# A change to a kernel

A Trainium2 kernel in raw Bass. Each change is traced through the code before it is run; then its result is given, and at the end why.

## The inputs

From the reference program:

~~~python
kernel_name = 'mk_seq_postln_d2_jaxref_r8_9fff14'
~~~

The reference program's inputs, by name, type and shape:

~~~text
L0_attn_q: float32 [2, 1024, 128]
L0_attn_Wq: float32 [128, 128]
L0_attn_Wk: float32 [128, 128]
L0_attn_Wv: float32 [128, 128]
L0_attn_Wo: float32 [128, 128]
L0_attn_gamma: float32 [16]
L0_ffn_gate_w: float32 [64, 128]
L0_ffn_gate_bias: float32 [64]
L0_ffn_Wg: float32 [64, 88, 128]
L0_ffn_Wu: float32 [64, 88, 128]
L0_ffn_Wd: float32 [64, 128, 88]
L0_ffn_Sg: float32 [176, 128]
L0_ffn_Su: float32 [176, 128]
L0_ffn_Sd: float32 [128, 176]
L1_attn_W_q: float32 [128, 128]
L1_attn_W_k: float32 [128, 128]
L1_attn_W_v: float32 [128, 128]
L1_attn_W_o: float32 [128, 128]
L1_attn_W_down_kv: float32 [128, 32]
L1_attn_W_up_k: float32 [32, 128]
L1_attn_W_up_v: float32 [32, 128]
L1_ffn_Wfc_s: float32 [128, 512]
L1_ffn_bfc_s: float32 [512]
L1_ffn_Wproj_s: float32 [512, 128]
L1_ffn_bproj_s: float32 [128]
L1_ffn_Wr: float32 [128, 8]
L1_ffn_Wfc: float32 [8, 128, 512]
L1_ffn_bfc: float32 [8, 512]
L1_ffn_Wproj: float32 [8, 512, 128]
L1_ffn_bproj: float32 [8, 128]
~~~

## The kernel

This version passes the check below. Parts that the changes do not touch are left out, as marked.

~~~python
from contextlib import ExitStack
import numpy as np
import concourse.bass as bass
from concourse import mybir
F32 = mybir.dt.float32
F32R = mybir.dt.float32r
BF16 = mybir.dt.bfloat16
ALU = mybir.AluOpType
ACT = mybir.ActivationFunctionType
AX = mybir.AxisListType
B, S, E = 2, 1024, 128
TOK = B * S
P = 128
H, HD = 16, 8
HQ = 4
NQUAD = H // HQ
NIT = B * NQUAD
HP = P // HQ
KB = S // P
GW = 512
NG = TOK // GW
NPART = 3
PAIRS = NPART * NPART * HD
ONES_ROW = 96
EPS = 1e-5
BF16_ONES = float(np.array([0x3F803F80], np.uint32).view(np.float32)[0])
NE0, I0 = 64, 88
NGRP, GSZ, TOPG, TOP0 = 8, 8, 4, 8
ROUTED_SCALE = 2.5
CH0 = NE0 * I0 // P
SHI = 2 * I0
CHS = -(-SHI // P)
DL = 32
DECAY = 0.01
NE1, HID = 8, 512
CH1 = HID // P
class Sems:
    def __init__(self, nc, ctx):
        self.nc, self.ctx = nc, ctx
    def __call__(self, name):
        return self.ctx.enter_context(self.nc.semaphore(name))
def wait(eng, sem, value):
    if not isinstance(value, int) or value > 0:
        eng.wait_ge(sem, value)
def sbuf(nc, ctx):
# ... lines 46 to 137 stand in the diff
def pieces(a, b, cut=GW):
    while a < b:
        e = min(b, (a // cut + 1) * cut)
        yield a, e
        a = e
def attention_l0(nc, x_dram, wv, gamma, QS, KS, QN, KN, OALL):
    NT = len(TILES0)
    RING, LAG = 3, 2
    STEPS = 1 + NT * HQ
    LOADS = (3 + 3 + 2 + 2) * 16
    assert STEPS % RING == 0
    with ExitStack() as ctx:
        sb, pb, sem = sbuf(nc, ctx), psum(nc, ctx), Sems(nc, ctx)
        QP = [sb(f"a0_QP{s}", [P, HQ, S], BF16) for s in range(2)]
        KP = [sb(f"a0_KP{s}", [P, HQ, S], BF16) for s in range(2)]
        XB = [sb(f"a0_XB{s}", [P, S], F32) for s in range(2)]
        WV = [sb(f"a0_WV{s}", [P, P], F32) for s in range(2)]
        V = [sb(f"a0_V{s}", [P, S], F32) for s in range(2)]
        PR = [sb(f"a0_PR{T}", [P, HQ, S], F32) for T in range(NT)]
        gam, ng, lo, hi = (sb(f"a0_{n}", [P, H], F32) for n in ("gam", "ng", "lo", "hi"))
        ring = [pb(f"a0_ring{r}", S) for r in range(RING)]
        OUT = pb("a0_OUT", S)
        pack_loaded = [sem(f"pack_loaded{s}") for s in range(2)]
        slot_set = [sem(f"slot_set{s}") for s in range(2)]
        gamma_loaded, gamma_ready = sem("gamma_loaded"), sem("gamma_ready")
        ring_filled, ring_read, clamped, masked, pv_done, out_read = (
            sem(n) for n in ("ring_filled", "ring_read", "clamped", "masked", "pv_done", "out_read"))
        def set_slot(eng, nc_eng, s):
            for n, (rows, value) in enumerate(((QP[s][64:96], 0.0), (QP[s][96:P], BF16_ONES),
# ... lines 167 to 171 left out
        with nc.Block() as block:
            @block.sync
            def _(sp):
                sp.dma_start(gam[:], gamma.partition_broadcast(P)).then_inc(gamma_loaded, 16)
                def load(b, q, s):
                    tok, heads = bass.ds(b * S, S), bass.ds(q * HQ, HQ)
                    got = pack_loaded[s]
                    for r in range(NPART):
                        rows = slice(r * 24, r * 24 + 24)
                        sp.dma_start(QP[s][rows], QS[heads, :, :, tok].rearrange("h i d t -> (i d) h t")).then_inc(got, 16)
                        sp.dma_start(KP[s][rows], KS[heads, r:r + 3, :, tok].rearrange("h i d t -> (i d) h t")).then_inc(got, 16)
                    sp.dma_start(QP[s][PAIRS:PAIRS + 3], QN[heads, :, tok].rearrange("h i t -> i h t")).then_inc(got, 16)
                    sp.dma_start(KP[s][ONES_ROW:ONES_ROW + 3], KN[heads, :, tok].rearrange("h i t -> i h t")).then_inc(got, 16)
                    sp.dma_start(XB[s][:], x_dram[:, tok]).then_inc(got, 16)
                    sp.dma_start(WV[s][:], wv[bass.ds(q, 1)].rearrange("a e n -> (a e) n")).then_inc(got, 16)
# ... lines 187 to 189 left out
                with sp.Fori(1, NIT // 2) as k:
                    for s in range(2):
                        sp.wait_ge(ring_read, (k * 2 + (s - 1)) * STEPS)
# ... lines 193 to 195 left out
            def _(pool):
                set_slot(pool, nc.gpsimd, 1)
                def mask(it, T, s):
                    for j in range(HQ):
                        pool.wait_ge(clamped, it * (NT * HQ) + (T * HQ + j + 1))
                        pool.nop(nofuse=True)
                        for kb, c0, n in TILES0[T]:
                            d = PR[T][:, j, c0 + n - P:c0 + n]
                            last = nc.gpsimd.affine_select(out=d, in_=d, compare_op=ALU.is_gt, fill=0.0, base=0,
                                                           pattern=[[-1, P]], channel_multiplier=1)
                        last.then_inc(masked, 1)
                with pool.Fori(0, NIT // 2) as k:
                    for s in range(2):
                        for T in range(NT):
                            mask(k * 2 + s, T, s)
            @block.tensor
            def _(pe):
                def values(it, k, s):
                    pe.wait_ge(pack_loaded[s], k * LOADS + LOADS)
                    if not isinstance(it, int) or it > 0:
                        pe.wait_ge(ring_read, it * STEPS - RING + 1)
                    for kb in range(KB):
                        last = nc.tensor.matmul(ring[0][:, kb * P:(kb + 1) * P], XB[s][:, kb * P:(kb + 1) * P],
                                                WV[s][:], start=True, stop=True)
                    last.then_inc(ring_filled, 1)
                def scores(it, T, j, s):
                    n = 1 + T * HQ + j
                    if not isinstance(it, int) or it > 0 or n >= RING:
                        pe.wait_ge(ring_read, it * STEPS + (n - RING + 1))
                    for kb, c0, w in TILES0[T]:
                        for a, b in pieces(c0, c0 + w):
                            last = nc.tensor.matmul(ring[n % RING][:, a:b], KP[s][:, j, kb * P:(kb + 1) * P],
                                                    QP[s][:, j, a - c0:b - c0], start=True, stop=True)
                    last.then_inc(ring_filled, 1)
                def weigh(it, T, s, quarter):
# ... lines 231 to 234 left out
                    done = 0
                    for kb, c0, w in TILES0[T]:
                        for a, b in pieces(0, w, GW // 2):
                            at, done = done, done + b - a
                            if at // (GW // 2) != quarter:
                                continue
                            for j in range(HQ):
                                rows = slice(j * HP, (j + 1) * HP)
                                last = nc.tensor.matmul(OUT[rows, a:b], V[s][:, kb * P + j * HP:kb * P + (j + 1) * HP],
                                                        PR[T][:, j, c0 + a:c0 + b], start=(T == 0 and a % GW == 0),
                                                        stop=(T == NT - 1), skip_group_check=True)
                    if quarter == (WIDTH0[T] - 1) // (GW // 2):
                        last.then_inc(pv_done, 1)
# ... lines 248 to 272 left out
            def _(act):
                act.wait_ge(gamma_ready, 3)
                def pair(it, b_quad, s, first):
                    act.wait_ge(ring_filled, it * STEPS + 1)
# ... lines 277 to 324 left out
def add_and_norm(nc, name, X, Y, consts, terms=None, loads=()):
    mean_of = consts["mean_of"]
    with ExitStack() as ctx:
        sb, pb, sem = sbuf(nc, ctx), psum(nc, ctx), Sems(nc, ctx)
# ... lines 329 to 333 left out
        loaded, delta, y_ready, mean, centred, squared, variance, dev, inv, done, eps_set = (
            sem(f"{name}_{n}") for n in ("loaded", "delta", "y_ready", "mean", "centred", "squared", "variance",
                                     "dev", "inv", "done", "eps_set"))
        def grp(t, g):
            return t[:, g * GW:(g + 1) * GW]
        with nc.Block() as block:
            if loads:
                @block.sync
                def _(sp):
                    for tile, src in loads:
                        sp.dma_start(tile, src).then_inc(loaded, 16)
            @block.tensor
            def _(pe):
                if terms:
                    pe.wait_ge(loaded, 16 * len(loads))
                    for g in range(NG):
                        pairs = terms(g)
                        for n, (a, b) in enumerate(pairs):
                            last = nc.tensor.matmul(first[g][:], a, b, start=(n == 0), stop=(n == len(pairs) - 1))
                        last.then_inc(delta, 1)
                for g in range(NG):
                    if terms:
                        pe.wait_ge(y_ready, g + 1)
                    nc.tensor.matmul(first[g][:], mean_of[:], grp(Y, g), start=True, stop=True).then_inc(mean, 1)
                for g in range(NG):
                    pe.wait_ge(squared, g + 1)
                    nc.tensor.matmul(var[g][:], mean_of[:], Q[g][:], start=True, stop=True).then_inc(variance, 1)
# ... lines 361 to 378 left out
            def _(act):
                act.wait_ge(eps_set, 1)
                for g in range(NG):
                    act.wait_ge(centred, g + 1)
                    nc.scalar.activation(Q[g][:], C[g][:], ACT.Square).then_inc(squared, 1)
                for g in range(NG):
                    act.wait_ge(variance, g + 1)
                    nc.scalar.activation(D[g][:], var[g][:], ACT.Sqrt, bias=eps[:]).then_inc(dev, 1)
NT_TOK = TOK // P
def route_l0(nc, X, gate_w, gate_bias, earlier, consts, GT):
    with ExitStack() as ctx:
        sb, pb, sem = sbuf(nc, ctx), psum(nc, ctx), Sems(nc, ctx)
        W = sb("r0_W", [P, NE0], F32)
# ... lines 392 to 403 left out
        loaded, logits, scored, step, turned, copied = (
            sem(f"r0_{n}") for n in ("loaded", "logits", "scored", "step", "turned", "copied"))
        with nc.Block() as block:
            @block.sync
            def _(sp):
                sp.dma_start(W[:], gate_w).then_inc(loaded, 16)
                sp.dma_start(bias[:], gate_bias.partition_broadcast(P)).then_inc(loaded, 16)
                sp.dma_start(tri[:], earlier.partition_broadcast(P)).then_inc(loaded, 16)
            @block.tensor
            def _(pe):
                pe.wait_ge(loaded, 48)
                for t in range(NT_TOK):
                    last = nc.tensor.matmul(psL[:, t * NE0:(t + 1) * NE0], X[:, t * P:(t + 1) * P], W[:],
                                            start=True, stop=True)
                last.then_inc(logits, 1)
                pe.wait_ge(copied, 2)
                for t in range(NT_TOK):
                    last = nc.tensor.transpose(psT[t // 4][:, (t % 4) * P:(t % 4 + 1) * P],
                                               rw[:, t].rearrange("p a e -> p (a e)"), consts["ident"][:])
                    if t % 4 == 3:
                        last.then_inc(turned, 1)
            @block.scalar
            def _(act):
                act.wait_ge(logits, 1)
                nc.scalar.activation(sc[:].rearrange("p t e -> p (t e)"), psL[:], ACT.Sigmoid).then_inc(scored, 1)
# ... lines 429 to 481 left out
        sb, pb, sem = sbuf(nc, ctx), psum(nc, ctx), Sems(nc, ctx)
# ... lines 483 to 504 left out
            def _(sp):
                def load(c, s):
                    sp.dma_start(RAW[s][:], w_chunks[bass.ds(c, 1)].rearrange("a p k n -> (a p) k n")).then_inc(w_loaded[s], 16)
                    sp.dma_start(SELF[s][:], sel_chunks[bass.ds(c, 1)].rearrange("a p n -> (a p) n")).then_inc(w_loaded[s], 16)
                load(0, 0)
                load(1, 1)
                with sp.Fori(1, NCH // 2) as k:
                    for s in range(2):
                        sp.wait_ge(down_done, (k * 2 + (s - 1)) * NG)
                        sp.nop(nofuse=True)
                        load(k * 2 + s, s)
            @block.gpsimd
            def _(pool):
                with pool.Fori(0, NCH // 2) as k:
                    for s in range(2):
                        pool.wait_ge(w_loaded[s], k * 32 + 32)
                        pool.nop(nofuse=True)
                        nc.gpsimd.tensor_copy(WH[s][:], RAW[s][:, 0:2, :]).then_inc(w_split[s], 1)
                        nc.gpsimd.tensor_copy(SEL[s][:], SELF[s][:]).then_inc(w_split[s], 1)
                        pool.wait_ge(w_split[s], k * 3 + 2)
                        nc.gpsimd.tensor_tensor(WL[s][:], RAW[s][:, 0:2, :], WH[s][:].bitcast(F32),
                                                ALU.subtract).then_inc(w_split[s], 1)
# ... lines 527 to 564 left out
            def _(act):
                def silu(n, g, free):
                    act.wait_ge(gate_ready, n + 1)
                    if free:
                        act.wait_ge(mul_done, n - 1)
                    nc.scalar.activation(SG[g % 2][:], psG[g % 2][:], ACT.Silu).then_inc(silu_done, 1)
                for n in range(NSH):
                    silu(n, n % NG, n >= 2)
                with act.Fori(1, NCH // 2) as k:
                    for i in range(2 * NG):
                        silu(k * (2 * NG) + i, i % NG, True)
# ... lines 576 to 602 left out
def project_l1(nc, X, weights, decays, QS, KS, LATD):
    NV = 4
    STORES = (3, 3, 5, 5)
    with ExitStack() as ctx:
        sb, pb, sem = sbuf(nc, ctx), psum(nc, ctx), Sems(nc, ctx)
        W = {n: sb(f"p1_{n}", list(w.shape), F32) for n, w in weights.items()}
        DEC = sb("p1_DEC", [P, NV, S], F32)
        kv, lat = sb("p1_kv", [P, TOK], F32), sb("p1_lat", [DL, TOK], F32)
        val, rest = sb("p1_val", [P, NV, TOK], F32), sb("p1_rest", [P, NV, TOK], F32)
        part = sb("p1_part", [P, NV, NPART, TOK], BF16)
        psQ, psKV, psL, psK = ([pb(f"p1_{n}{s}") for s in range(2)] for n in ("psQ", "psKV", "psL", "psK"))
        loaded, dec_loaded, q_ready, kv_ready, kv_read, lat_ready, lat_read, k_ready, val_done, rest_done, part1, part2, part3, stored = (
            sem(f"p1_{n}") for n in ("loaded", "dec_loaded", "q_ready", "kv_ready", "kv_read", "lat_ready", "lat_read", "k_ready",
                                     "val_done", "rest_done", "part1", "part2", "part3", "stored"))
        def grp(g):
            return slice(g * GW, (g + 1) * GW)
        with nc.Block() as block:
            @block.sync
            def _(sp):
                for n, w in weights.items():
                    sp.dma_start(W[n][:], w).then_inc(loaded, 16)
                sp.dma_start(DEC[:], decays.partition_broadcast(P)).then_inc(dec_loaded, 16)
                for g in range(NG):
                    sp.wait_ge(lat_read, g + 1)
                    sp.dma_start(LATD[:, grp(g)], lat[:, grp(g)]).then_inc(stored, 16)
                    for w in range(NV):
                        dst = (QS if w < 2 else KS)[w % 2]
                        for i, written in enumerate((part1, part2, part3)):
                            sp.wait_ge(written, g * NV + w + 1)
                            for at in range(i, STORES[w], NPART):
                                sp.dma_start(dst[:, at, :, grp(g)], part[:, w, i, grp(g)]).then_inc(stored, 16)
                sp.wait_ge(stored, NG * (1 + sum(STORES)) * 16)
# ... lines 635 to 691 left out
            def _(dve):
                dve.wait_ge(dec_loaded, 16)
                for g in range(NG):
                    pos = slice((g % 2) * GW, (g % 2 + 1) * GW)
                    for w in range(NV + 1):
                        if w < NV:
                            if w % 2 == 0:
                                dve.wait_ge(k_ready if w else q_ready, g + 1)
                            src = (psQ if w < 2 else psK)[g % 2]
                            nc.vector.tensor_tensor(val[:, w, grp(g)], src[:], DEC[:, w, pos], ALU.mult).then_inc(val_done, 1)
                        if w:
                            dve.wait_ge(part1, g * NV + w)
                            nc.vector.tensor_tensor(rest[:, w - 1, grp(g)], val[:, w - 1, grp(g)], part[:, w - 1, 0, grp(g)],
                                                    ALU.subtract).then_inc(rest_done, 1)
            @block.gpsimd
            def _(pool):
                for g in range(NG):
                    for w in range(NV):
                        pool.wait_ge(part2, g * NV + w + 1)
                        nc.gpsimd.tensor_tensor(part[:, w, 2, grp(g)], rest[:, w, grp(g)], part[:, w, 1, grp(g)],
                                                ALU.subtract).then_inc(part3, 1)
SLOTS1 = 3
def attention_l1(nc, upv, correct, ident16, QS, KS, LATD, OD):
    NT = KB + 1
    LAG = 2
    NS = NT * HQ * 2
    NM = KB * HQ * 2
    MS = NM + 4
    LOADS = (6 + 6 + 2) * 16
    assert NS % 3 == 0 and SLOTS1 * MS % 3 == 0
    with ExitStack() as ctx:
        sb, pb, sem = sbuf(nc, ctx), psum(nc, ctx), Sems(nc, ctx)
        QP = [sb(f"a1_QP{s}", [P, 2, HQ, S], BF16) for s in range(SLOTS1)]
        KP = [sb(f"a1_KP{s}", [P, 2, HQ, S], BF16) for s in range(SLOTS1)]
        LAT = [sb(f"a1_LAT{s}", [DL, S], F32) for s in range(SLOTS1)]
        WV = [sb(f"a1_WV{s}", [DL, P], F32) for s in range(SLOTS1)]
        V = [sb(f"a1_V{s}", [P, S], F32) for s in range(SLOTS1)]
# ... lines 729 to 739 left out
        OUT = pb("a1_OUT", S)
# ... lines 741 to 759 left out
        with nc.Block() as block:
            @block.sync
            def _(sp):
                def load(b, q, s):
                    tok, heads = bass.ds(b * S, S), bass.ds(q * HQ, HQ)
# ... lines 765 to 800 left out
            def _(pool):
                set_slot(pool, nc.gpsimd, 1)
                with pool.Fori(0, NIT) as it:
                    for T in range(NT):
                        for j in range(HQ):
                            pool.wait_ge(s_read, it * NS + (T * HQ + j + 1) * 2)
                            pool.nop(nofuse=True)
                            if T:
                                d = PR[T % 3][:, j, (T - 1) * P:T * P]
                                last = nc.gpsimd.affine_select(out=d, in_=d, compare_op=ALU.is_ge, fill=0.0, base=0,
                                                               pattern=[[-1, P]], channel_multiplier=1)
                            if T < KB:
                                d = PR[T % 3][:, j, T * P:(T + 1) * P]
                                last = nc.gpsimd.affine_select(out=d, in_=d, compare_op=ALU.is_gt, fill=0.0, base=0,
# ... lines 815 to 817 left out
            def _(pe):
# ... lines 819 to 821 left out
                def max_scores(it, i, s):
                    sb_, j, half = i // (2 * HQ), (i // 2) % HQ, i % 2
# ... lines 824 to 826 left out
                    for a, b, var in ((t0, split, 1), (split, t0 + GW, 0)):
                        if a < b:
                            last = nc.tensor.matmul(mring[(s * MS + i) % 3][:, a - t0:b - t0],
# ... lines 830 to 832 left out
                def turn_max(it, i, s):
                    part = i - NM
# ... lines 835 to 838 left out
                def values(it, i, s):
                    ring_free(it, i)
                    half = i - NM - 2
                    for n in range(4):
                        kb = half * 4 + n
                        last = nc.tensor.matmul(mring[(s * MS + i) % 3][:, n * P:(n + 1) * P], LAT[s][:, kb * P:(kb + 1) * P], WV[s][:],
                                                start=True, stop=True)
                    last.then_inc(m_filled, 1)
                def scores(it, T, j, half, s):
# ... lines 848 to 852 left out
                    for a, b, kb, var in score_cols(T):
                        if a // GW == half:
                            last = nc.tensor.matmul(ring[n % 3][:, a - half * GW:b - half * GW],
# ... lines 856 to 858 left out
                def weigh(it, T, s, quarter):
# ... lines 860 to 866 left out
                    for a, b, kb, var in score_cols(T):
                        a, b = max(a, q0), min(b, q1)
                        if a < b:
                            for j in range(HQ):
                                last = nc.tensor.matmul(OUT[j * HP:(j + 1) * HP, a:b],
# ... lines 872 to 874 left out
                    if quarter == 3:
                        last.then_inc(pv_done, 1)
# ... lines 877 to 923 left out
            def _(act):
                def pair(it):
                    for T in range(NT):
                        for i in range(2 * HQ):
                            n, half = T * HQ * 2 + i, i % 2
                            act.wait_ge(s_filled, it * NS + (n + 1))
                            if i == 0 and not (known(it) and T < 3):
                                act.wait_ge(pv_done, it * NT + (T - 2))
                            nc.scalar.activation(PR[T % 3][:, i // 2, half * GW:(half + 1) * GW], ring[n % 3][:],
                                                 ACT.Exp).then_inc(s_read, 1)
                pair(0)
                with act.Fori(1, NIT) as it:
                    pair(it)
            @block.vector
            def _(dve):
                def take_max(it, i, s):
                    sb_, j, half = i // (2 * HQ), (i // 2) % HQ, i % 2
                    dve.wait_ge(m_filled, it * MS + (i + 1))
                    out = half_max[:, j, sb_, half:half + 1]
                    if sb_ // 4 == half:
                        c = 384 - (sb_ % 4) * P
                        dve.nop(nofuse=True)
                        nc.vector.tensor_tensor_reduce(out=junk[:, j % 2, :], in0=mring[(s * MS + i) % 3][:], in1=COR[:, c:c + GW], scale=1.0,
                                                       scalar=-3.0e38, op0=ALU.mult, op1=ALU.max, accum_out=out).then_inc(m_read, 1)
                    else:
                        nc.vector.tensor_reduce(out, mring[(s * MS + i) % 3][:], AX.X, ALU.max).then_inc(m_read, 1)
                def finish_max(it, s):
# ... lines 951 to 954 left out
                    nc.vector.tensor_scalar(neg[:], neg[:], -1.0, None, ALU.mult).then_inc(neg_done, 1)
# ... lines 956 to 958 left out
                    nc.vector.tensor_tensor(neg_part[:, 1, :], neg[:], neg_part[:, 0, :], ALU.subtract).then_inc(neg_done, 1)
                    if not known(it) or it > 0:
                        dve.wait_ge(m_rows, it * 64)
                    for part in range(2):
                        i = NM + part
                        dve.wait_ge(m_filled, it * MS + (i + 1))
                        nc.vector.tensor_copy(MT[:, part, :], mring[(s * MS + i) % 3][0:HQ * KB, 0:P // 2].bitcast(BF16)).then_inc(m_read, 1)
                    if not known(it) or it > 2:
                        dve.wait_ge(pv_done, (it - 2) * NT)
                    for half in range(2):
                        i = NM + 2 + half
                        dve.wait_ge(m_filled, it * MS + (i + 1))
                        heads = V[s][:].rearrange("p (n c) -> p n c", c=HP)[:, half * 16:half * 16 + 16, 0:HD]
                        src = mring[(s * MS + i) % 3][:].rearrange("p (n c) -> p n c", c=HP)[:, :, 0:HD]
                        nc.vector.tensor_copy(heads, src).then_inc(m_read, 1)
# ... lines 974 to 988 left out
                    nc.vector.memset(V[s][:], 0.0).then_inc(v_set, 1)
                dve.wait_ge(v_set, SLOTS1)
                for s in range(SLOTS1):
                    ones = V[s][:].rearrange("p (n c) -> p n c", c=HP)[:, :, HD:HD + 1]
                    nc.vector.memset(ones, 1.0).then_inc(v_set, 1)
                dve.wait_ge(v_set, 2 * SLOTS1)
                set_slot(dve, nc.vector, 2)
                dve.wait_ge(cor_loaded, 32)
                for i in range(NM):
                    take_max(0, i, 0)
                finish_max(0, 0)
                pair(0, 0, True, False)
                with dve.Fori(0, 2) as k:
                    for r in range(SLOTS1):
                        pair(k * 3 + (r + 1), (r + 1) % SLOTS1, False, False)
                pair(NIT - 1, (NIT - 1) % SLOTS1, False, True)
                copy_out(NIT - 1)
def normalise(nc, OD, OALL, den_pick, consts):
# ... lines 1007 to 1051 stand in the diff
    with ExitStack() as ctx:
        sb, pb, sem = sbuf(nc, ctx), psum(nc, ctx), Sems(nc, ctx)
        W = sb("r1_W", [P, NE1], F32)
        tri = sb("r1_tri", [P, NE1, NE1], F32)
        lg, pr = sb("r1_lg", [P, NT_TOK, NE1], F32), sb("r1_pr", [P, NT_TOK, NE1], F32)
        sm = sb("r1_sm", [P, NT_TOK], F32)
        t1, t2 = (sb(f"r1_{n}", [P, NT_TOK, NE1, NE1], F32) for n in ("t1", "t2"))
        gates = sb("r1_gates", [P, NT_TOK, 2, G1], F32)
        psL = pb("r1_psL")
        psT = [pb(f"r1_psT{g}") for g in range(NG)]
        loaded, logits, shifted, exped, step, copied, turned = (
            sem(f"r1_{n}") for n in ("loaded", "logits", "shifted", "exped", "step", "copied", "turned"))
        with nc.Block() as block:
            @block.sync
            def _(sp):
                sp.dma_start(W[:], wr).then_inc(loaded, 16)
                sp.dma_start(tri[:], earlier.partition_broadcast(P)).then_inc(loaded, 16)
            @block.tensor
            def _(pe):
                pe.wait_ge(loaded, 32)
                for t in range(NT_TOK):
                    last = nc.tensor.matmul(psL[:, t * NE1:(t + 1) * NE1], X[:, t * P:(t + 1) * P], W[:], start=True, stop=True)
                last.then_inc(logits, 1)
                pe.wait_ge(copied, 2)
                for t in range(NT_TOK):
                    last = nc.tensor.transpose(psT[t // 4][0:2 * G1, (t % 4) * P:(t % 4 + 1) * P],
                                               gates[:, t].rearrange("p a e -> p (a e)"), consts["ident"][:])
                    if t % 4 == 3:
                        last.then_inc(turned, 1)
            @block.scalar
            def _(act):
                act.wait_ge(shifted, 1)
                nc.scalar.activation(pr[:], lg[:], ACT.Exp).then_inc(exped, 1)
            @block.vector
            def _(dve):
# ... lines 1087 to 1092 left out
                wide = lambda t: t.unsqueeze(2).to_broadcast([P, NT_TOK, NE1])
# ... lines 1094 to 1096 left out
                dve.wait_ge(loaded, 32)
# ... lines 1098 to 1100 left out
                v.tensor_tensor(lg[:], psl, wide(sm[:]), ALU.subtract).then_inc(shifted, 1)
# ... lines 1102 to 1116 left out
                for a in range(2):
                    v.tensor_tensor(gates[:, :, a, 0:NE1], pr[:], wide(sm[:]), ALU.mult).then_inc(copied, 1)
# ... lines 1119 to 1123 left out
def experts_l1(nc, X, Y, GT, w_experts, sel_experts, bias_fc, bias_proj):
    NX = NE1 + 1
    SE = NG * CH1
    with ExitStack() as ctx:
        sb, pb, sem = sbuf(nc, ctx), psum(nc, ctx), Sems(nc, ctx)
# ... lines 1129 to 1141 left out
        x_split, bias_loaded = sem("x_split"), sem("bias_loaded")
        w_loaded = [sem(f"w_loaded{s}") for s in range(2)]
        w_split = [sem(f"w_split{s}") for s in range(2)]
        hid_ready, gate_ready, gelu_done, h_ready, down_done, y_done = (
            sem(n) for n in ("hid_ready", "gate_ready", "gelu_done", "h_ready", "down_done", "y_done"))
        with nc.Block() as block:
            @block.sync
            def _(sp):
                def load(e, s):
                    sp.dma_start(RAW[s][:], w_experts[bass.ds(e, 1)].rearrange("a p k n -> (a p) k n")).then_inc(w_loaded[s], 16)
                    sp.dma_start(SELF[s][:], sel_experts[bass.ds(e, 1)].rearrange("a p n -> (a p) n")).then_inc(w_loaded[s], 16)
# ... lines 1153 to 1164 left out
            def _(pool):
                def split(count, s):
                    pool.wait_ge(w_loaded[s], count * 32 + 32)
                    pool.nop(nofuse=True)
                    nc.gpsimd.tensor_copy(WH[s][:], RAW[s][:, 0, :]).then_inc(w_split[s], 1)
                    nc.gpsimd.tensor_copy(SEL[s][:], SELF[s][:]).then_inc(w_split[s], 1)
                    pool.wait_ge(w_split[s], count * 3 + 2)
                    nc.gpsimd.tensor_tensor(WL[s][:], RAW[s][:, 0, :], WH[s][:].bitcast(F32), ALU.subtract).then_inc(w_split[s], 1)
                split(0, 0)
                with pool.Fori(0, NX // 2) as k:
                    split(k, 1)
                    split(k + 1, 0)
# ... lines 1177 to 1212 left out
            def _(act):
                act.wait_ge(bias_loaded, 32)
                def gelu(e, i, free):
# ... lines 1216 to 1220 left out
                    nc.scalar.activation(GL[i % 2][:], psF[i % 2][:], ACT.Gelu_apprx_tanh,
                                         bias=BF[:, bass.ds(e * CH1 + i % CH1, 1)]).then_inc(gelu_done, 1)
# ... lines 1223 to 1228 left out
            def _(dve):
                nc.vector.tensor_copy(XH[:], X[:]).then_inc(x_split, 1)
                dve.wait_ge(x_split, 1)
                nc.vector.tensor_tensor(XL[:], X[:], XH[:].bitcast(F32), ALU.subtract).then_inc(x_split, 1)
                def hidden(e, i, free):
# ... lines 1234 to 1239 left out
                    nc.vector.tensor_tensor(HT[i % 2][:], GL[i % 2][:], psR[(i // CH1) % 2][:], ALU.mult).then_inc(h_ready, 1)
# ... lines 1241 to 1250 left out
def build(nc, a, out):
# ... lines 1252 to 1259 left out
    with ExitStack() as ctx:
        sb = sbuf(nc, ctx)
        X = sb("X", [P, TOK], F32)
        mean_of, ident = sb("mean_of", [P, P], F32), sb("ident", [P, P], F32)
        consts = dict(mean_of=mean_of, ident=ident)
        loaded, stored = Sems(nc, ctx)("x_loaded"), Sems(nc, ctx)("out_stored_all")
        with nc.Block() as block:
            @block.sync
            def _(sp):
                for tile, src in ((X, a["xT"]), (mean_of, a["mean_of"]), (ident, a["ident"])):
                    sp.dma_start(tile[:], src).then_inc(loaded, 16)
                sp.wait_ge(loaded, 48)
        def output_terms(quads, OALL):
            def terms(g):
                b, half = g // 2, g % 2
# ... lines 1275 to 1277 left out
        with ExitStack() as part:
            OALL = sbuf(nc, part)("OALL0", [P, NIT, S], F32)
# ... lines 1280 to 1289 left out
        with ExitStack() as part:
            OALL = sbuf(nc, part)("OALL1", [P, NIT, S], F32)
            normalise(nc, o1, OALL, a["den_pick"], consts)
            Y, WO = sbuf(nc, part)("Y_a1", [P, TOK], F32), sbuf(nc, part)("WO1", [P, NQUAD, P], F32)
            add_and_norm(nc, "n1a", X, Y, consts, output_terms(WO, OALL), ((WO[:], a["wo1"].rearrange("q p n -> p q n")),))
        with ExitStack() as part:
            Y, GT = sbuf(nc, part)("Y_m1", [P, TOK], F32), sbuf(nc, part)("GT1", [2 * G1, TOK], F32R)
            route_l1(nc, X, a["wr"], a["earlier"], consts, GT)
            experts_l1(nc, X, Y, GT, a["w_experts"], a["sel_experts"], a["bias_fc"], a["bias_proj"])
            add_and_norm(nc, "n1m", X, Y, consts)
        with nc.Block() as block:
            @block.sync
            def _(sp):
                sp.dma_start(out, X[:]).then_inc(stored, 16)
                sp.wait_ge(stored, 16)
def kernel(**inputs):
# ... lines 1306 to 1308 left out
    w = {n: np.asarray(v) for n, v in inputs.items()}
    def by_quad(m):
        o = np.zeros((NQUAD, m.shape[0], HQ, HP), m.dtype)
        o[..., :HD] = m.reshape(m.shape[0], NQUAD, HQ, HD).transpose(1, 0, 2, 3)
        return o.reshape(NQUAD, m.shape[0], P)
    def stacked(routed, shared):
        o = np.zeros((CHS + CH0, P, P), routed.dtype)
# ... lines 1316 to 1321 left out
    sel0 = np.zeros((CHS + CH0, 2, NE0, P), np.float32)
    rows = np.arange(CH0 * P)
    sel0[CHS + rows // P, :, rows // I0, rows % P] = 1
    first = np.concatenate([w["L1_ffn_Wfc"], w["L1_ffn_Wfc_s"][None]])
    second = np.concatenate([w["L1_ffn_Wproj"], w["L1_ffn_Wproj_s"][None]])
    second = second.reshape(NE1 + 1, CH1, P, P).transpose(0, 2, 1, 3).reshape(NE1 + 1, P, HID)
    bias_fc = np.concatenate([w["L1_ffn_bfc"], w["L1_ffn_bfc_s"][None]]).reshape(-1, P).T
    bias_proj = np.zeros((2, G1, P), np.float32)
    bias_proj[:, :NE1 + 1] = np.concatenate([w["L1_ffn_bproj"], w["L1_ffn_bproj_s"][None]])
    sel1 = np.zeros((NE1 + 1, 2, G1, P), np.float32)
    for e in range(NE1 + 1):
        sel1[e, :, e] = 1
    pos = DECAY * (np.arange(S) - S // 2)
    scale = E ** -0.5
    decays = np.stack([scale * np.exp(pos), scale * np.exp(-pos), np.exp(-pos), np.exp(pos)])
    correct = np.ones((P, 896))
    row, col = np.arange(P)[:, None], np.arange(P)[None, :]
    correct[:, 384:512] = np.exp(-2 * DECAY * np.maximum(col - row, 0))
    den_pick = np.zeros((HQ, HP, HQ), np.float32)
    for j in range(HQ):
        den_pick[j, HD, j] = 1
    arrays = {
# ... lines 1344 to 1350 stand in the diff
        "wq": w["L1_attn_W_q"], "wk": w["L1_attn_W_k"], "wv": w["L1_attn_W_v"], "down": w["L1_attn_W_down_kv"],
        "upk": w["L1_attn_W_up_k"], "upv": by_quad(w["L1_attn_W_up_v"]),
        "wo1": by_quad(w["L1_attn_W_o"].T).transpose(0, 2, 1), "decays": decays.astype(np.float32),
        "correct": correct.astype(np.float32), "ident16": np.eye(P).astype(ml_dtypes.bfloat16),
        "ident": np.eye(P).astype(np.float32), "mean_of": np.full((P, P), 1 / E, np.float32),
        "den_pick": den_pick.reshape(P, HQ), "wr": w["L1_ffn_Wr"],
        "w_experts": np.stack([first, second], 2), "sel_experts": sel1.reshape(NE1 + 1, 2 * G1, P),
        "bias_fc": bias_fc, "bias_proj": bias_proj.reshape(2 * G1, P),
    }
    arrays = {f"in_{n}": np.ascontiguousarray(v) for n, v in arrays.items()}
    nc = bacc.Bacc("TRN2", target_bir_lowering=False, num_devices=1)
    aps = {n[3:]: nc.dram_tensor(n, v.shape, mybir.dt.from_np(v.dtype), kind="ExternalInput").ap() for n, v in arrays.items()}
    out = nc.dram_tensor("out_xT", (P, TOK), F32, kind="ExternalOutput").ap()
    build(nc, aps, out)
    r = run_bass_kernel_spmd(nc, [arrays], core_ids=[0])
    return r.results[0]["out_xT"].T.reshape(B, S, E)
~~~

## The check

Each version is built for the chip and then run in the instruction-level simulator with its race detector on. The run must end, and the outputs must be finite and agree with the reference within bounds. A version can fail by a data race, a semaphore race, a deadlock, NaN or inf, wrong values, a read of memory that it has not written, or a refusal by the build. The simulator fills memory that was never written with NaN and refuses most reads of bytes that still belong to an earlier tile.

## Change 1, to the kernel above

~~~diff
--- before.py
+++ after.py
@@ -46,92 +46,96 @@
     return lambda name, shape, dt: ctx.enter_context(nc.sbuf_tensor(name, shape, dt))
 def psum(nc, ctx):
     return lambda name, width=GW: ctx.enter_context(nc.psum_tensor(name, [P, width], F32))
-def split3(dve, nc, done, n, parts, rest, src, ready=None):
-    p1, p2, p3 = parts
-    nc.vector.tensor_copy(p1, src).then_inc(done, 1)
-    dve.wait_ge(done, n + 1)
-    nc.vector.tensor_tensor(rest, src, p1, ALU.subtract).then_inc(done, 1)
-    dve.wait_ge(done, n + 2)
-    nc.vector.tensor_copy(p2, rest).then_inc(done, 1)
-    dve.wait_ge(done, n + 3)
-    nc.vector.tensor_tensor(p3, rest, p2, ALU.subtract).then_inc(done, 1)
 def project_l0(nc, X, wq, wk, headsel, QS, KS, QN, KN):
+    ROWS = 32
     with ExitStack() as ctx:
         sb, pb, sem = sbuf(nc, ctx), psum(nc, ctx), Sems(nc, ctx)
         Wq, Wk = sb("p0_Wq", [P, P], F32), sb("p0_Wk", [P, P], F32)
-        Hs = sb("p0_Hs", [P, H], F32)
-        sq, sk = sb("p0_sq", [P, GW], F32), sb("p0_sk", [P, GW], F32)
-        k2 = sb("p0_k2", [P, GW], F32)
-        rest = sb("p0_rest", [P, 4, GW], F32)
-        qp, kp = sb("p0_qp", [P, NPART, GW], BF16), sb("p0_kp", [P, NPART, GW], BF16)
-        qn, kn = sb("p0_qn", [H, NPART, GW], BF16), sb("p0_kn", [H, NPART, GW], BF16)
-        psQ, psK, psQN, psKN = pb("p0_psQ"), pb("p0_psK"), pb("p0_psQN"), pb("p0_psKN")
-        loaded, proj_ready, sq_ready, norm_ready = sem("loaded"), sem("proj_ready"), sem("sq_ready"), sem("norm_ready")
-        split_done, stored = sem("split_done"), sem("stored")
-        STEPS = 16
-        STORES = 3 + 5 + 3 + 3
+        Hs = sb("p0_Hs", [P, ROWS], F32)
+        square = sb("p0_square", [P, 2, TOK], F32)
+        k2 = sb("p0_k2", [P, TOK], F32)
+        rest = sb("p0_rest", [P, 2, TOK], F32)
+        part = sb("p0_part", [P, 2, NPART, TOK], BF16)
+        nrest = sb("p0_nrest", [2 * ROWS, TOK], F32)
+        npart = sb("p0_npart", [2 * ROWS, NPART, TOK], BF16)
+        psQ, psK, psN = ([pb(f"p0_{n}{s}") for s in range(2)] for n in ("psQ", "psK", "psN"))
+        (loaded, proj_ready, squared, k2_done, norm_ready, part1, rest_done, part2, part3, norm_step, norm3, stored) = (
+            sem(f"p0_{n}") for n in ("loaded", "proj_ready", "squared", "k2_done", "norm_ready", "part1", "rest_done",
+                                     "part2", "part3", "norm_step", "norm3", "stored"))
+        def grp(g):
+            return slice(g * GW, (g + 1) * GW)
         with nc.Block() as block:
             @block.sync
             def _(sp):
                 sp.dma_start(Wq[:], wq).then_inc(loaded, 16)
                 sp.dma_start(Wk[:], wk).then_inc(loaded, 16)
                 sp.dma_start(Hs[:], headsel).then_inc(loaded, 16)
-                def group(g):
-                    tok = bass.ds(g * GW, GW)
-                    wait(sp, split_done, g * STEPS + 8)
-                    for i in range(NPART):
-                        sp.dma_start(QS[:, i, :, tok], qp[:, i, :]).then_inc(stored, 16)
-                    for i in range(NPART + 2):
-                        sp.dma_start(KS[:, i, :, tok], kp[:, i % NPART, :]).then_inc(stored, 16)
-                    wait(sp, split_done, (g + 1) * STEPS)
-                    sp.dma_start(QN[:, :, tok], qn[:]).then_inc(stored, 16)
-                    sp.dma_start(KN[:, :, tok], kn[:]).then_inc(stored, 16)
-                group(0)
-                with sp.Fori(1, NG) as g:
-                    group(g)
-                sp.wait_ge(stored, NG * (STORES - 4) * 16)
+                for g in range(NG):
+                    for m, (dst, copies) in enumerate(((QS, NPART), (KS, NPART + 2))):
+                        for i, written in enumerate((part1, part2, part3)):
+                            sp.wait_ge(written, g * 2 + m + 1)
+                            for at in range(i, copies, NPART):
+                                sp.dma_start(dst[:, at, :, grp(g)], part[:, m, i, grp(g)]).then_inc(stored, 16)
+                    sp.wait_ge(norm_step, g * 3 + 3)
+                    sp.wait_ge(norm3, g + 1)
+                    sp.dma_start(QN[:, :, grp(g)], npart[0:H, :, grp(g)]).then_inc(stored, 16)
+                    sp.dma_start(KN[:, :, grp(g)], npart[ROWS:ROWS + H, :, grp(g)]).then_inc(stored, 16)
+                sp.wait_ge(stored, NG * (NPART + NPART + 2 + 2) * 16)
             @block.tensor
             def _(pe):
                 pe.wait_ge(loaded, 48)
-                def group(g):
-                    xg = X[:, bass.ds(g * GW, GW)]
-                    wait(pe, split_done, g * STEPS)
-                    nc.tensor.matmul(psQ[:], Wq[:], xg, start=True, stop=True).then_inc(proj_ready, 1)
-                    nc.tensor.matmul(psK[:], Wk[:], xg, start=True, stop=True).then_inc(proj_ready, 1)
-                    wait(pe, sq_ready, g * 3 + 1)
-                    nc.tensor.matmul(psQN[0:H, :], Hs[:], sq[:], start=True, stop=True).then_inc(norm_ready, 1)
-                    wait(pe, sq_ready, g * 3 + 2)
-                    nc.tensor.matmul(psKN[0:H, :], Hs[:], sk[:], start=True, stop=True).then_inc(norm_ready, 1)
-                group(0)
-                with pe.Fori(1, NG) as g:
-                    group(g)
+                def project(g):
+                    if g >= 2:
+                        pe.wait_ge(squared, (g - 1) * 2)
+                        pe.wait_ge(part1, (g - 1) * 2)
+                        pe.wait_ge(rest_done, (g - 1) * 2)
+                    nc.tensor.matmul(psQ[g % 2][:], Wq[:], X[:, grp(g)], start=True, stop=True).then_inc(proj_ready, 1)
+                    nc.tensor.matmul(psK[g % 2][:], Wk[:], X[:, grp(g)], start=True, stop=True).then_inc(proj_ready, 1)
+                project(0)
+                for g in range(NG):
+                    if g + 1 < NG:
+                        project(g + 1)
+                    if g >= 2:
+                        pe.wait_ge(norm_step, (g - 2) * 3 + 2)
+                    for m in range(2):
+                        pe.wait_ge(squared, g * 2 + m + 1)
+                        nc.tensor.matmul(psN[g % 2][m * ROWS:(m + 1) * ROWS, :], Hs[:], square[:, m, grp(g)],
+                                         start=True, stop=True).then_inc(norm_ready, 1)
             @block.scalar
             def _(act):
-                def group(g):
-                    wait(act, proj_ready, g * 2 + 1)
-                    wait(act, norm_ready, g * 2)
-                    nc.scalar.activation(sq[:], psQ[:], ACT.Square).then_inc(sq_ready, 1)
-                    wait(act, proj_ready, g * 2 + 2)
-                    nc.scalar.activation(sk[:], psK[:], ACT.Square).then_inc(sq_ready, 1)
-                    wait(act, split_done, g * STEPS)
-                    nc.scalar.activation(k2[:], psK[:], ACT.Copy, scale=-2.0).then_inc(sq_ready, 1)
-                group(0)
-                with act.Fori(1, NG) as g:
-                    group(g)
+                for g in range(NG):
+                    for m, ps in enumerate((psQ, psK)):
+                        act.wait_ge(proj_ready, g * 2 + m + 1)
+                        nc.scalar.activation(part[:, m, 0, grp(g)], ps[g % 2][:], ACT.Copy, scale=(1.0, -2.0)[m]).then_inc(part1, 1)
+                        nc.scalar.activation(square[:, m, grp(g)], ps[g % 2][:], ACT.Square).then_inc(squared, 1)
+                    for m in range(2):
+                        act.wait_ge(rest_done, g * 2 + m + 1)
+                        nc.scalar.activation(part[:, m, 1, grp(g)], rest[:, m, grp(g)], ACT.Copy).then_inc(part2, 1)
             @block.vector
             def _(dve):
-                def group(g):
-                    n = g * STEPS
-                    wait(dve, stored, g * ((STORES - 4) * 16))
-                    wait(dve, sq_ready, g * 3 + 3)
-                    split3(dve, nc, split_done, n, [qp[:, i, :] for i in range(3)], rest[:, 0, :], psQ[:])
-                    split3(dve, nc, split_done, n + 4, [kp[:, i, :] for i in range(3)], rest[:, 1, :], k2[:])
-                    wait(dve, norm_ready, g * 2 + 2)
-                    split3(dve, nc, split_done, n + 8, [qn[:, i, :] for i in range(3)], rest[0:H, 2, :], psQN[0:H, :])
-                    split3(dve, nc, split_done, n + 12, [kn[:, i, :] for i in range(3)], rest[0:H, 3, :], psKN[0:H, :])
-                group(0)
-                with dve.Fori(1, NG) as g:
-                    group(g)
+                for g in range(NG):
+                    dve.wait_ge(squared, g * 2 + 1)
+                    nc.vector.tensor_tensor(rest[:, 0, grp(g)], psQ[g % 2][:], part[:, 0, 0, grp(g)], ALU.subtract).then_inc(rest_done, 1)
+                    dve.wait_ge(squared, g * 2 + 2)
+                    nc.vector.tensor_scalar(k2[:, grp(g)], psK[g % 2][:], -2.0, None, ALU.mult).then_inc(k2_done, 1)
+                    dve.wait_ge(k2_done, g + 1)
+                    nc.vector.tensor_tensor(rest[:, 1, grp(g)], k2[:, grp(g)], part[:, 1, 0, grp(g)], ALU.subtract).then_inc(rest_done, 1)
+                    dve.wait_ge(norm_ready, g * 2 + 2)
+                    norm = psN[g % 2][0:2 * ROWS, :]
+                    nc.vector.tensor_copy(npart[:, 0, grp(g)], norm).then_inc(norm_step, 1)
+                    dve.wait_ge(norm_step, g * 3 + 1)
+                    nc.vector.tensor_tensor(nrest[:, grp(g)], norm, npart[:, 0, grp(g)], ALU.subtract).then_inc(norm_step, 1)
+                    dve.wait_ge(norm_step, g * 3 + 2)
+                    nc.vector.tensor_copy(npart[:, 1, grp(g)], nrest[:, grp(g)]).then_inc(norm_step, 1)
+            @block.gpsimd
+            def _(pool):
+                for g in range(NG):
+                    for m in range(2):
+                        pool.wait_ge(part2, g * 2 + m + 1)
+                        nc.gpsimd.tensor_tensor(part[:, m, 2, grp(g)], rest[:, m, grp(g)], part[:, m, 1, grp(g)],
+                                                ALU.subtract).then_inc(part3, 1)
+                    pool.wait_ge(norm_step, g * 3 + 3)
+                    nc.gpsimd.tensor_tensor(npart[:, 2, grp(g)], nrest[:, grp(g)], npart[:, 1, grp(g)], ALU.subtract).then_inc(norm3, 1)
 TILES0 = [[(7, 0, 1024)], [(6, 0, 896), (0, 896, 128)], [(5, 0, 768), (1, 768, 256)],
           [(4, 0, 640), (2, 640, 384)], [(3, 0, 512)]]
 WIDTH0 = [sum(r[2] for r in t) for t in TILES0]
@@ -1007,45 +1011,58 @@
     with ExitStack() as ctx:
         sb, pb, sem = sbuf(nc, ctx), psum(nc, ctx), Sems(nc, ctx)
         pick = sb("n_pick", [P, HQ], F32)
-        rec = sb("n_rec", [P, NIT * KB, HQ], F32)
-        psD = pb("n_psD")
+        rec = sb("n_rec", [P, NIT, KB, HQ], F32)
+        psD = [pb(f"n_psD{r}") for r in range(2)]
         psB = [pb(f"n_psB{r}") for r in range(4)]
-        loaded, pick_loaded, dens, inverse, spread, scaled = (
-            sem(f"n_{n}") for n in ("loaded", "pick_loaded", "dens", "inverse", "spread", "scaled"))
+        pick_loaded, dens, inverse, spread, scaled = (
+            sem(f"n_{n}") for n in ("pick_loaded", "dens", "inverse", "spread", "scaled"))
+        loaded = [sem(f"n_loaded{it}") for it in range(NIT)]
         with nc.Block() as block:
             @block.sync
             def _(sp):
                 sp.dma_start(pick[:], den_pick).then_inc(pick_loaded, 16)
                 for it in range(NIT):
-                    sp.dma_start(OALL[:, it, :], OD[it]).then_inc(loaded, 16)
+                    sp.dma_start(OALL[:, it, :], OD[it]).then_inc(loaded[it], 16)
             @block.tensor
             def _(pe):
                 pe.wait_ge(pick_loaded, 16)
-                pe.wait_ge(loaded, 16 * NIT)
+                def sums(it):
+                    pe.wait_ge(loaded[it], 16)
+                    if it >= 2:
+                        pe.wait_ge(inverse, it - 1)
+                    for kb in range(KB):
+                        last = nc.tensor.matmul(psD[it % 2][:, kb * HQ:(kb + 1) * HQ], OALL[:, it, kb * P:(kb + 1) * P],
+                                                pick[:], start=True, stop=True)
+                    last.then_inc(dens, 1)
+                sums(0)
                 for it in range(NIT):
-                    for kb in range(KB):
-                        n = it * KB + kb
-                        last = nc.tensor.matmul(psD[:, n * HQ:(n + 1) * HQ], OALL[:, it, kb * P:(kb + 1) * P], pick[:],
-                                                start=True, stop=True)
-                last.then_inc(dens, 1)
-                pe.wait_ge(inverse, 1)
-                for u in range(2 * NIT):
-                    if u >= 4:
-                        pe.wait_ge(scaled, u - 3)
-                    for n in range(4):
-                        for j in range(HQ):
-                            col = rec[:, u * 4 + n, j:j + 1].to_broadcast([P, HP])
-                            last = nc.tensor.matmul(psB[u % 4][j * HP:(j + 1) * HP, n * P:(n + 1) * P], col,
-                                                    consts["ident"][:], start=True, stop=True)
-                    last.then_inc(spread, 1)
+                    if it + 1 < NIT:
+                        sums(it + 1)
+                    pe.wait_ge(inverse, it + 1)
+                    for half in range(2):
+                        u = it * 2 + half
+                        if u >= 4:
+                            pe.wait_ge(scaled, u - 3)
+                        for n in range(4):
+                            for j in range(HQ):
+                                col = rec[:, it, half * 4 + n, j:j + 1].to_broadcast([P, HP])
+                                last = nc.tensor.matmul(psB[u % 4][j * HP:(j + 1) * HP, n * P:(n + 1) * P], col,
+                                                        consts["ident"][:], start=True, stop=True)
+                        last.then_inc(spread, 1)
             @block.vector
             def _(dve):
-                dve.wait_ge(dens, 1)
-                nc.vector.reciprocal(rec[:].rearrange("p n j -> p (n j)"), psD[:, 0:NIT * KB * HQ]).then_inc(inverse, 1)
-                for u in range(2 * NIT):
-                    dve.wait_ge(spread, u + 1)
-                    o = OALL[:, u // 2, (u % 2) * GW:(u % 2 + 1) * GW]
-                    nc.vector.tensor_tensor(o, o, psB[u % 4][:], ALU.mult).then_inc(scaled, 1)
+                def invert(it):
+                    dve.wait_ge(dens, it + 1)
+                    nc.vector.reciprocal(rec[:, it].rearrange("p n j -> p (n j)"), psD[it % 2][:, 0:KB * HQ]).then_inc(inverse, 1)
+                invert(0)
+                for it in range(NIT):
+                    if it + 1 < NIT:
+                        invert(it + 1)
+                    for half in range(2):
+                        u = it * 2 + half
+                        dve.wait_ge(spread, u + 1)
+                        o = OALL[:, it, half * GW:(half + 1) * GW]
+                        nc.vector.tensor_tensor(o, o, psB[u % 4][:], ALU.mult).then_inc(scaled, 1)
                 dve.wait_ge(scaled, 2 * NIT)
 G1 = 32
 def route_l1(nc, X, wr, earlier, consts, GT):
@@ -1344,7 +1361,7 @@
         "xT": w["L0_attn_q"].reshape(TOK, E).T,
         "wq0": w["L0_attn_Wq"], "wk0": w["L0_attn_Wk"], "wv0": by_quad(w["L0_attn_Wv"]),
         "wo0": by_quad(w["L0_attn_Wo"].T).transpose(0, 2, 1), "gamma": w["L0_attn_gamma"],
-        "head_sum": np.repeat(np.eye(H), HD, 0).astype(np.float32),
+        "head_sum": np.repeat(np.eye(H, 32), HD, 0).astype(np.float32),
         "gate_w": w["L0_ffn_gate_w"].T, "gate_bias": w["L0_ffn_gate_bias"],
         "earlier": np.tril(np.ones((NGRP, NGRP)), -1).astype(np.float32),
         "w_chunks": np.stack([gate, up, down], 2), "sel_chunks": sel0.reshape(-1, P, P),
~~~

### Trace

1. The hunks in order.
 - `split3` is removed.
 - `project_l0` buffers: `Hs` widens to [128,32]. `square`, `k2`, `rest`, `part`, `nrest` and `npart` become full-TOK tiles. `psQ`, `psK` and `psN` get two banks each, and there are twelve semaphores.
 - `project_l0` sync: a static loop over NG=4 stores each part under `part1`, `part2`, `part3`, and the norms under `norm_step` and `norm3`.
 - `project_l0` tensor: `project(g)` runs one group ahead, and the norm matmuls go to rows 0-31 and 32-63 of `psN[g%2]`.
 - `project_l0` scalar: part 0, squares and part 1. Vector: rests, `k2` and the norm split. Gpsimd (new): part 2 and norm part 2.
 - `normalise`: `rec` becomes 4-D, `psD` has two banks, `loaded` is one semaphore per `it`, and sums and inverses are pipelined.
 - `head_sum`: `np.eye(H, 32)`.

2. Space and shapes. PSUM in `project_l0` is 3 names x 2 = 6 banks of 8; `normalise` uses 2 + 4 = 6. The SBUF tiles come to 16 + 8 + 16 + 24 + 8 + 12 KiB plus about 1.1 KiB of weights, near 85 KiB. `X` adds 8 and `OALL0` would add 32 if open, well below 208 KiB. `np.repeat(np.eye(16,32), 8, 0)` is [128,32], which equals `Hs`. Columns 16..31 are zero, so rows 16-31 and 48-63 of `psN` are written, with finite zeros.

3. Can `project` overwrite a bank still being read? For g=2 it waits `squared`>=2, `part1`>=2 and `rest_done`>=2: all ACT readers of group 0 and both rests. The `k2` read of `psK[0]` has no wait of its own here, but the second rest issues after `dve.wait_ge(k2_done, g + 1)`, so `rest_done`=2 implies it. For g=3 the values are 4, covering group 1. Closed.

4. Do ACT and DVE meet in one bank? DVE reads `psQ[g%2]` after `squared`>=2g+1, the second ACT read of that bank. It reads `psK[g%2]` after 2g+2, the second ACT read there. While DVE is on `psQ[g%2]`, ACT may be on `psK[g%2]` or the next group's bank. The later `part2` copies read SBUF `rest`. No shared bank.

5. DVE reads `part[:, 0, 0, grp(g)]` in the first rest, but waits only on `squared`; the writer increments `part1`. Is the write covered? ACT issues the part copy, then the Square, and `squared` is attached to the Square. The Trainium skill's PSUM page calls the ScalarE queue strict FIFO and says engine-attached updates fire on completion. With one such queue, the Square's completion stands behind the copy's. The skill's warning about same-engine reads concerns a next instruction with no semaphore; here the reader is on another engine behind a later instruction's increment. The `mask` function relies on the same form on Pool: several `affine_select` and only `last.then_inc(masked, 1)`. The second rest reads `part[:,1,0]` after `squared`>=2g+2, alike. This holds, though it is less direct than a `part1` wait.

6. `psN`. `Hs` gives M=32, so m=0 writes partitions 0-31 and m=1 writes 32-63 of one bank. These are separate quadrants, so one `start=True` does not clear the other's bits, and nothing accumulates anyway. DVE reads after `norm_ready`>=2g+2, when both are done. Reuse at g=2 waits `norm_step`>=2, the copy and subtract of group 0; at g=3 it waits 5, those of group 1. The third step of each group reads only `nrest`. Closed.

7. DVE same-engine chains: `k2` to rest through `k2_done`>=g+1; copy, subtract, copy through `norm_step` 3g+1 and 3g+2. At g=3 these are 10 and 11, and the consumers wait 12. Each vector `tensor_tensor` has one PSUM input at most, and its inputs start at partition 0. Closed.

8. Pool. `part2`>=2g+m+1 follows ACT's `rest_done` wait, so `rest` and `part[:,m,1]` are both written. `norm_step`>=3g+3 covers `nrest` and `npart[:,1]`. All operands are in SBUF, which is what GpSimd needs. Rows 0..63 of `nrest` and `npart` are fully written, so no unwritten row is read.

9. Stores. For K, `range(i, 5, 3)` gives at=0,3 from part 0, 1,4 from part 1 and 2 from part 2, the old `i % NPART`. Q gets 0,1,2. The norms take `npart[0:16]` and `npart[32:48]`, the rows of m=0 and m=1. The count is 4 x (3+5+2) x 16 = 640, equal to the loop. No source tile is rewritten, so dropping the old per-group `stored` wait on DVE exposes nothing.

10. Could `project_l0` deadlock? PE at g=1 runs `project(2)`, needing `rest_done`>=2. DVE does those before its group-0 norm wait, from `squared` 1 and 2, which need only `project(0)`. PE at g=2 needs `rest_done`>=4 for `project(3)`. DVE reaches it after the group-0 norm, whose matmuls PE has already issued. ACT waits `rest_done`>=2g+1 only after its squares of g. Every wait points backwards.

11. Values. ACT Copy with scale -2.0 gives bf16(-2K), and `k2` on DVE gives exact -2K, so rest = k2 - part 0 as before. Q uses 1.0. The norms sum squares of unscaled K as before.

12. `normalise`. `sums(0)` and `sums(1)` fill banks 0 and 1; `sums(2)` waits `inverse`>=1, the read of bank 0, and `sums(7)` waits 6, covering it=5. `invert(it)` waits `dens`>=it+1. DVE's `invert(2)` needs `dens`>=3, which PE issues after spreads 0 and 1, and those need only `inverse`>=1. PE at it=2 needs `inverse`>=3 and `scaled`>=1, both reachable. At u=15 `scaled`>=12 covers u=11, the last user of `psB[3]`. The `OALL` multiply is after `spread`, which PE issues after its own `loaded[it]` wait and past `sums(it)`. The index `rec[:, it, half*4+n]` equals the old `u*4+n`. Each `loaded[it]` has one DMA, so 16 is met only by it.

13. Is `split3` still called? No printed line calls it, and `project_l1` does its own split. Left-out lines cannot be judged.

14. Every new access met a closing line. The riskiest is DVE's read of `part[:, m, 0]`, closed by `squared` on the later ACT instruction of a FIFO queue. The expected result is that the version runs and agrees with the reference; if it failed, a data race at that read would be the first place.

Verdict before the run: it passes the check (chance of passing: 86 in 100).

### Result

The version passed the check.

## Why change 1 passed

A near version failed with a data race:

~~~text
PsumBankConflict: PSUM bank conflict (core 0): DVE READ(p0_psQ0) and the earlier Activation READ(p0_psQ0) both use PSUM bank 0, partitions 0-31, and nothing orders them: the earlier instruction is Activation instruction #2 and engine DVE is only synchronized with Activation instructions through #1.
Prior Instruction I-186 : ACT Activation out=[dt.float32@p0_square_set:[[4096, 128], [1, 512]]] in=[dt.float32@p0_psQ0_set:[[512, 128], [1, 512]], 0, 1, 0] func=ActivationFunctionType.Square  update:S[p0_squared]++1
[cut]
~~~

From that version to this one:

~~~diff
--- before.py
+++ after.py
@@ -115,9 +115,8 @@
             def _(dve):
                 for g in range(NG):
-                    dve.wait_ge(part1, g * 2 + 1)
+                    dve.wait_ge(squared, g * 2 + 1)
                     nc.vector.tensor_tensor(rest[:, 0, grp(g)], psQ[g % 2][:], part[:, 0, 0, grp(g)], ALU.subtract).then_inc(rest_done, 1)
-                    dve.wait_ge(proj_ready, g * 2 + 2)
+                    dve.wait_ge(squared, g * 2 + 2)
                     nc.vector.tensor_scalar(k2[:, grp(g)], psK[g % 2][:], -2.0, None, ALU.mult).then_inc(k2_done, 1)
-                    dve.wait_ge(part1, g * 2 + 2)
                     dve.wait_ge(k2_done, g + 1)
                     nc.vector.tensor_tensor(rest[:, 1, grp(g)], k2[:, grp(g)], part[:, 1, 0, grp(g)], ALU.subtract).then_inc(rest_done, 1)
@@ -1016,6 +1015,6 @@
         psD = [pb(f"n_psD{r}") for r in range(2)]
         psB = [pb(f"n_psB{r}") for r in range(4)]
-        loaded, pick_loaded, dens, inverse, spread, scaled = (
-            sem(f"n_{n}") for n in ("loaded", "pick_loaded", "dens", "inverse", "spread", "scaled"))
+        pick_loaded, dens, inverse, spread, scaled = (
+            sem(f"n_{n}") for n in ("pick_loaded", "dens", "inverse", "spread", "scaled"))
         loaded = [sem(f"n_loaded{it}") for it in range(NIT)]
         with nc.Block() as block:
~~~

The place most easily broken is the PSUM bank of `psQ[g % 2]`. ACT reads it twice per group: the `ACT.Copy` that increments `part1`, then the `ACT.Square` that increments `squared`. DVE then reads it in the first `rest` subtract. All three are reads, but the Trainium skill's PSUM page says two engines on one bank and quadrant at once collide, "reads against reads included".

The line that keeps it right is `dve.wait_ge(squared, g * 2 + 1)`: DVE starts after ACT's second and last read of that bank. For `psK` the matching line is `dve.wait_ge(squared, g * 2 + 2)`.

The near version waited on `part1`, the first ACT read. Its message says so: the earlier access is the Square of `p0_psQ0`, Activation instruction #2, and DVE is synchronized only through #1. The `psK` read, which waited only on `proj_ready`, was likely exposed as well; the message does not name it.

Dropping the `part1` waits costs nothing. The Square follows the copy on ACT's queue, which the skill calls strict FIFO, and its increment fires on completion, so `squared` covers the write of `part[:, m, 0]`. The simulator accepted that order; the chip was not run.

The trace in hindsight. Step 4 decided it: it places DVE's reads of `psQ` and `psK` after `squared` 2g+1 and 2g+2, the second ACT read of each bank, which is the order the near version lacked. Step 5 correctly closes the read of `part[:, 0, 0, grp(g)]`.

One clause of step 4 is too wide: ACT cannot be on the next group's bank while DVE reads `psQ[g%2]`, because ACT first waits for `rest_done`>=2g+2. This does not change the step's conclusion.

Step 14 ranks that `part` read as the riskiest. In the near version the reported conflict was the PSUM read of step 4, while the `part` read was covered directly by `part1`. The pass settles step 5's doubt about the indirect wait for the simulator only. Step 13 left open a call of `split3` in left-out lines; the pass shows no such call stopped the build or run.

To carry over. When a change gives two engines readers of one PSUM bank, check that the later engine waits for the other engine's last access to that bank, not only for the value it needs; two reads conflict too.
